# A change to a kernel

A Trainium2 kernel in raw Bass. Each change is traced through the code before it is run; then its result is given, and at the end why.

## The inputs

The reference program's inputs, by name, type and shape:

~~~text
x: float32 [4, 1024, 1024]
ctx_1024: float32 [4, 1024, 512]
L0_attn_w_qkv: float32 [1024, 3072]
L0_attn_w_out: float32 [1024, 1024]
L0_xattn_Wq: float32 [128, 512]
L0_xattn_bq: float32 [128]
L0_xattn_Wk: float32 [128, 512]
L0_xattn_bk: float32 [128]
L0_ffn_select_weight: float32 [8, 1024, 8]
L0_ffn_select_mean_diff: float32 [8, 1024]
L0_ffn_imp_center: float32 [8]
L0_ffn_imp_slope: float32 [8]
L0_ffn_lora_update: float32 [8, 1024, 8]
L0_ffn_lora_degen: float32 [8, 1024, 8]
L0_ffn_bias_w: float32 [8, 1024]
L0_ffn_debias_w: float32 [8, 1024]
~~~

## The kernel

This version passes the check below. Parts that the changes do not touch are left out, as marked.

~~~python
from contextlib import ExitStack
import concourse.bass as bass
from concourse import mybir
F32 = mybir.dt.float32
F32R = mybir.dt.float32r
BF16 = mybir.dt.bfloat16
F16 = mybir.dt.float16
I32 = mybir.dt.int32
ALU = mybir.AluOpType
ACT = mybir.ActivationFunctionType
AX_X = mybir.AxisListType.X
P = 128
BATCH, SEQ, DM = 4, 1024, 1024
HEADS, HD = 16, 64
PAIRS = HEADS // 2
TB = SEQ // P
KC = DM // P
CTX, CD = 512, 128
CC = CTX // P
CQ = SEQ // 4
EXPERTS, SEL, LOW = 8, 8, 8
FW = EXPERTS * SEL + EXPERTS * LOW + EXPERTS
GK = EXPERTS * LOW + EXPERTS
HALF = 512
EPS = 1e-5
PARTS = 4
# ... lines 27 to 35 left out
DVE_BODY = """
    X0 L70- L71- CL21 R0 X1 L00 L01 X2 R1 WL2+ L10 R2 X3 CL00+ L11 R3 OL1- X4 L20 L21 L30 L31 R4 CL01+
    X5 L40 L41 R5 WL0++ CL10+ L50 X6 OL0 L51 R6 CL11+ L60 L61 X7 WL1++ R7 CL20+
"""
ACT_BODY = """
    E00 E01 CH21 E10 E11 E20 E21 CH00+ E30 E31 OH1- E40 E41 CH01+ E50 E51 CH10+ OH0 E60 E61 CH11+ E70 E71
    CH20+
"""
POOL_BODY = """
# ... lines 45 to 84 stand in the diff
    SC3 P200+ P201+ P202+ P203+ P210+ P211+ P212+ P213+ S0+ S1+
"""
DVE_START = """
    AB0+ AB1+ CS SR00 SR01 AL0+ AB2+ SR02 AL1+ AB3+ SR03 AL2+ AB4+ SR04 AL3+ AB5+ SR05 AL4+ AB6+ SR06 AL5+ AB7+
    SR07 AL6+ AL7+ SC1 WL0+ SR10 SR11 SR12 CL00+ SR13 SR14 SR15 CL01+ SR16 SR17 SC2 WL1+ SR20 SR21 SR22 CL10+
    SR23 SR24 SR25 CL11+ SR26 SR27 SC3 WL2+ WL0++ CL20+ CL21+ WL1++
"""
ACT_START = """
    AX0+ AX1+ AX2+ AX3+ AX4+ AX5+ AX6+ AX7+ CH00+ CH01+ CH10+ CH11+ CH20+ CH21+
"""
POOL_START = """
    AS0+ AS1+ AH0+ AH1+ AS2+ AH2+ AS3+ AH3+ AS4+ AH4+ AS5+ AH5+ AS6+ AH6+ AS7+ AH7+ WH0+ WH1+ WH2+ WH0++ WH1++
"""
# ... lines 98 to 105 stand in the diff
        name = word.rstrip("+-")
        kind = name.rstrip("0123456789")
        order.append((kind, tuple(int(c) for c in name[len(kind):]), word.count("+") - word.count("-")))
    return order
def decoder_layer(nc, x, w_qkv, w_out, ctx_t, w_ctx, b_ctx, w_ffn, v_ffn, w_up, center, slope, out):
    es = ExitStack()
    with es:
        def sem(name):
            return es.enter_context(nc.semaphore(name))
        def sems(names):
            return [sem(n) for n in names.split()]
# ... lines 117 to 129 left out
        bias_c = sb(es, "bias_c", [P, 2])
        tile_max = sb(es, "tile_max", [P, 40])
        part_max = sb(es, "part_max", [P, 8])
        whole_max = sb(es, "whole_max", [P, 8])
# ... lines 134 to 136 left out
        up_w = sb(es, "up_w", [P, 8])
        back = sb(es, "back", [P, 4])
        sc, c_out, c_ffn, c_ffn2 = (back[:, i:i + 1] for i in range(4))
# ... lines 140 to 150 left out
        xt, wo = r1, r1
        o16 = r2[:, :].rearrange("p (t s k q) -> p t s k q", t=TB, s=2, k=KC)
        x1 = r2[:, :].bitcast(F32).rearrange("p (t d) -> p t d", t=TB)
# ... lines 154 to 167 left out
        cn = xh1 = probs0[:, :].bitcast(F16).rearrange("p (s h d) -> p s h d", s=2, h=2)
        with ExitStack() as s1:
# ... lines 170 to 172 left out
            g1 = sb(s1, "g1", [P, 8])
            low_h = sb(s1, "low_h", [P, GK])
# ... lines 175 to 187 stand in the diff
            wc_lo = sb(s2, "wc_lo", [P, 2, CC, CD], F32R)
        w16 = sb(es, "w16", [P, 3, 2, KC, P], F16)
        with ExitStack() as s3:
            qk_hi = sb(s3, "qk_hi", [P, 2, SEQ], F32R)
            qk_lo = sb(s3, "qk_lo", [P, 2, SEQ], F32R)
        with ExitStack() as s4:
            ffn_raw = sb(s4, "ffn_raw", [P, KC, FW])
            vec_raw = sb(s4, "vec_raw", [P, KC, 2 * EXPERTS])
            ffn_prod = sb(s4, "ffn_prod", [P, KC, FW])
            up_raw = sb(s4, "up_raw", [GK, DM])
# ... lines 198 to 216 stand in the diff
        t_in = [sem(f"t_in{s}") for s in range(2)]
        m_ok, oh_ok, o_ok = sems("m_ok oh_ok o_ok")
        a_in = [sem(f"a_in{s}") for s in range(2)]
        xt_in = [sem(f"xt_in{s}") for s in range(2)]
        a_bn, a_mv, a_ve, a_rs, a_sh, a_xn, a_hi, a_lo = sems("a_bn a_mv a_ve a_rs a_sh a_xn a_hi a_lo")
        b_bn, b_mv, b_ve, b_rs, b_sh, b_xn, b_hi, b_lo, t2_in = sems("b_bn b_mv b_ve b_rs b_sh b_xn b_hi b_lo t2_in")
        d_bn, d_mv, d_ve, d_rs, d_sh, d_xn, d_hi, d_lo, t3_in = sems("d_bn d_mv d_ve d_rs d_sh d_xn d_hi d_lo t3_in")
        k_in, kh_ok, kl_ok, j_in, jh_ok, j_ok, g_mm, qh_ok, ql_ok = sems(
            "k_in kh_ok kl_ok j_in jh_ok j_ok g_mm qh_ok ql_ok")
        n_mm, n_peak, n_low, ce_ok, n_den, n_r, n_hi, n_lo = sems("n_mm n_peak n_low ce_ok n_den n_r n_hi n_lo")
        at_in = [sem(f"at_in{s}") for s in range(2)]
        xr_in = [sem(f"xr_in{s}") for s in range(2)]
        out_mm, x1_ok, xm_ok, x2_ok = sems("out_mm x1_ok xm_ok x2_ok")
        f_mm, f_step, f_z, f_e, f_w, f_g, f_x, l_turn, lt_ok, ll_ok, u_mm, y_ok, y_out = sems(
            "f_mm f_step f_z f_e f_w f_g f_x l_turn lt_ok ll_ok u_mm y_ok y_out")
        bodies = {e: steps(t) for e, t in zip("PE DVE ACT POOL SP".split(),
                                              (PE_BODY, DVE_BODY, ACT_BODY, POOL_BODY, SP_BODY))}
        tails = {e: steps(t) for e, t in zip("PE DVE ACT POOL SP".split(),
# ... lines 235 to 241 stand in the diff
                    attend(kind, args, off - 1)
                else:
                    rest(kind, args, 0)
            for n in range(BATCH * PAIRS):
                b, p = divmod(n, PAIRS)
                for kind, args, off in (tails if p == PAIRS - 1 else bodies)[engine]:
                    if kind in OF_PAIR:
                        m = n + off
                        if p == 0 and off == 0 and kind in ("CH", "CL"):
                            continue
                        if m // PAIRS == b or p == PAIRS - 1 and 0 <= m < BATCH * PAIRS:
# ... lines 253 to 264 stand in the diff
            return slice(h * HALF, (h + 1) * HALF)
        def block_of(t):
            return slice(t * P, (t + 1) * P)
        def scores(q):
            base = HALF * (q % 2) if q < PARTS else 0
# ... lines 270 to 275 stand in the diff
            at0 = (2 * j + s) * width
            return pn[:, q % 2, at0:at0 + width]
        def probs_part(q, j, width):
            return probs[q % 2][:, j * SEQ:j * SEQ + width]
        def room(q):
            g, i = divmod(q, PARTS)
# ... lines 282 to 285 left out
        def keys_of(g, j, s, kb):
            q, a = max(kb, PARTS * g), 2 * j + s
            at0, step = room(q)
            return bass.AP(pt.tensor, pt.offset + (at0 + a * (q + 1) + kb) * P,
                           [pt.ap[0], [(step + a) * P, PARTS * g + PARTS - q], [1, P]])
        def heads_out(g, s, p):
            return o16[:, PARTS * g:PARTS * g + PARTS, s, p, :]
        def heads_bank(g):
            return ps_o[:, g, :].rearrange("p (t q) -> p t q", q=P)
        with nc.Block() as block:
            @block.sync
            def _(sp):
                def attend(kind, a, n):
# ... lines 299 to 310 stand in the diff
                        if q >= PARTS + 2:
                            sp.wait_ge(m_ok, 2 * n + 1)
                        elif q < PARTS and n > 0:
                            sp.wait_ge(m_ok, 2 * n)
                            if n % PAIRS == 0:
                                sp.wait_ge(xm_ok, n)
                        sp.dma_start_transpose(turned(q), pn[:, q % 2, 0:4 * (q + 1) * P]).then_inc(t_in[q % 2], 16)
                    elif kind == "V":
                        sp.wait_ge(c_ok, 6 * n + 6)
# ... lines 320 to 323 left out
                def constants():
# ... lines 325 to 327 left out
                    sp.dma_start(center_b[:, :], center.broadcast_to([P, EXPERTS])).then_inc(set_in, 16)
                    sp.dma_start(slope_b[:, :], slope.broadcast_to([P, EXPERTS])).then_inc(set_in, 16)
                    sp.dma_start(bias_c[:, :], b_ctx).then_inc(set_in, 16)
                def rest(kind, a, b):
                    if kind == "SI":
                        j, i = a
                        if j < 3:
                            s = 8 * j + i
                            if s >= 16:
                                sp.wait_ge(scan_ok, s - 15)
# ... lines 338 to 346 stand in the diff
                        return
                    i, = a if a else (0,)
# ... lines 349 to 355 left out
                    elif kind == "AT":
# ... lines 357 to 359 left out
                        sp.dma_start_transpose(xt[:, :, :, :].rearrange("p s k q -> p (s k) q")[:, :, block_of(i)],
                                               xh1[:, T % 2, :, :].rearrange("p s d -> p (s d)")
# ... lines 362 to 371 stand in the diff
                    elif kind == "JI":
                        if i > 0:
                            sp.wait_ge(j_ok, 4 * b + i)
                        else:
                            sp.wait_ge(v_in, 16 * PAIRS * (b + 1))
                        sp.dma_start(ctx_raw[:, :, :], ctx_t[b, :, :, i * CQ:(i + 1) * CQ]).then_inc(j_in, 16)
# ... lines 378 to 385 stand in the diff
                        sp.wait_ge(m_ok, 2 * PAIRS * (b + 1))
                        sp.dma_start_transpose(at[:, :, :, :].rearrange("p s k q -> p (s k) q")[:, :, block_of(i)],
# ... lines 388 to 401 left out
                    elif kind == "YO":
                        sp.wait_ge(y_ok, T + 1)
                        sp.dma_start(out[b, i], x1[:, i, :]).then_inc(y_out, 16)
# ... lines 405 to 408 left out
            def _(pe):
                def three(ps, lhs, rhs, ks, start=True, stop=True):
                    for k in ks:
                        (lh, ll), (rh, rl) = lhs(k), rhs(k)
                        pe.matmul(ps, lh, rh, start=start and k == ks[0], stop=False)
                        pe.matmul(ps, lh, rl, start=False, stop=False)
                        mm = pe.matmul(ps, ll, rh, start=False, stop=stop and k == ks[-1])
                    return mm
                def attend(kind, a, n):
                    b, p = divmod(n, PAIRS)
                    if kind == "P":
                        t, h, part = a
                        m = 6 * n + 2 * t + h
                        if part == 0:
# ... lines 423 to 429 stand in the diff
                                if b > 0:
                                    pe.wait_ge(x2_ok, TB * b)
                            if p == 1 and t == 0 and b > 0:
                                pe.wait_ge(y_ok, TB * b)
                        mm = three(proj_bank(n, h), lambda c: (w16[:, t, 0, c, :], w16[:, t, 1, c, :]),
                                   lambda c: (xt[:, 0, c, half(h)], xt[:, 1, c, half(h)]),
                                   [2 * part, 2 * part + 1], part == 0, part == PARTS - 1)
                        if part == PARTS - 1:
                            mm.then_inc(part_ok, 1)
                    elif kind == "S":
                        q, = a
                        if q == 0:
                            pe.wait_ge(c_ok, 6 * n + (6 if p == 0 else 4))
# ... lines 443 to 457 left out
                        for j in range(2):
                            mm = pe.matmul(ps_s[:, j, to.stop - P:to.stop], ident_bf[:, :], mask_bf[:, :],
                                           start=False, stop=True, skip_group_check=True)
                        mm.then_inc(s_ok, 1)
                    elif kind == "M":
# ... lines 463 to 465 left out
                        pe.wait_ge(v_in, 16 * (n + 1))
                        if n > 0:
# ... lines 468 to 473 stand in the diff
                                for j in range(2):
                                    mm = pe.matmul(ps_o[rows(j), g, c:HALF], vn[:, n % 2, vs, kb, rows(j)],
                                                   keys_of(g, j, s, kb), start=kb == 0 and vs == 0 and s == 0,
                                                   stop=kb == PARTS * g + PARTS - 1 and vs == 1)
                        mm.then_inc(m_ok, 1)
                def constants():
                    pe.wait_ge(set_prod, 1)
                    pe.wait_ge(set_cst, 1)
                    for k in range(KC):
                        mm = pe.matmul(ps_p[:, 0, 0:FW], ones[:, :], ffn_prod[:, k, :], start=k == 0, stop=k == KC - 1)
                    mm.then_inc(set_mm, 1)
                def rest(kind, a, b):
                    if kind == "SC":
                        j, = a
# ... lines 488 to 498 stand in the diff
                        constants()
                        return
                    i, h = a if len(a) == 2 else (a[0], 0)
                    T = TB * b + i
                    if kind == "G":
# ... lines 504 to 518 stand in the diff
                            mm = three(ps_p[:, t, :], lambda c: (qk_hi[:, 0, block_of(i)], qk_lo[:, 0, block_of(i)]),
                                       lambda c: (qk_hi[:, 1, half(t)], qk_lo[:, 1, half(t)]), [0])
                        mm.then_inc(n_mm, 1)
# ... lines 522 to 534 stand in the diff
                    elif kind == "Z":
                        if h == 0:
# ... lines 537 to 540 left out
                            if i < 2:
                                pe.wait_ge(x1_ok, TB * b + 7 + i)
                            else:
                                pe.wait_ge(x2_ok, T - 1)
                        mm = three(ps_s[:, i % 2, half(h)], lambda c: (t2[:, i % 2, 0, c, :], t2[:, i % 2, 1, c, :]),
                                   lambda c: (at[:, 0, c, half(h)], at[:, 1, c, half(h)]), list(range(KC)))
                        if h == 1:
                            mm.then_inc(xm_ok, 1)
                    elif kind == "F":
# ... lines 550 to 552 left out
                        three(ps_o[:, 0, 0:FW], lambda c: (t3[:, i % 2, 0, c, :], t3[:, i % 2, 1, c, :]),
                              lambda c: (ffn16[:, 0, c, :], ffn16[:, 1, c, :]), list(range(KC))).then_inc(f_mm, 1)
                    elif kind == "D":
# ... lines 556 to 558 left out
                        pe.transpose(ps_o[0:GK, 1, 0:P], low_h[:, :], ident[:, :]).then_inc(l_turn, 1)
                    elif kind == "U":
# ... lines 561 to 565 left out
                        for t in range(2):
                            mm = three(ps_p[:, t, :], lambda c: (lt_hi[:, :], lt_lo[:, :]),
                                       lambda c: (up_hi[:, half(t)], up_lo[:, half(t)]), [0])
                        mm.then_inc(u_mm, 1)
                walk("PE", attend, rest)
            @block.scalar
            def _(act):
                def attend(kind, a, n):
                    b, p = divmod(n, PAIRS)
                    if kind == "CH":
                        t, h = a
                        m = 6 * n + 2 * t + h
                        act.wait_ge(part_ok, m + 1)
# ... lines 579 to 589 left out
                    elif kind == "E":
# ... lines 591 to 593 left out
                        if Q >= 2:
                            act.wait_ge(l_ok, 2 * Q - 3 + j)
# ... lines 596 to 603 left out
                    elif kind == "OH":
# ... lines 605 to 608 left out
                        if n == 0:
                            act.wait_ge(scan_ok, 24)
                        act.activation(heads_out(g, 0, p), heads_bank(g), ACT.Copy, scale=O_OUT).then_inc(oh_ok, 1)
                def rest(kind, a, b):
# ... lines 613 to 618 left out
                    elif kind == "KH":
                        act.wait_ge(k_in, 16 * (b + 1))
                        act.activation(wc_hi[:, :, :, :], wc_raw[:, :, :, :], ACT.Copy).then_inc(kh_ok, 1)
                    elif kind == "JH":
                        act.wait_ge(j_in, 16 * (4 * b + i + 1))
                        if i > 0:
                            act.wait_ge(g_mm, 8 * b + 2 * i)
                        else:
# ... lines 627 to 635 stand in the diff
                        if i < 2:
                            act.wait_ge(s_ok, TB * PAIRS * (b + 1))
                        else:
                            act.wait_ge(n_lo, T - 1)
                        act.activation(c_probs[:, i % 2, :], ps_p[:, :, :].rearrange("p h d -> p (h d)"), ACT.Exp,
                                       bias=c_low[:, i:i + 1], scale=1.0, accum_out=c_den[:, i:i + 1]).then_inc(ce_ok, 1)
                    elif kind == "LX":
# ... lines 643 to 645 left out
                        else:
                            for s in range(2):
                                act.wait_ge(t_in[s], 16 * 4 * PAIRS * (b + 1))
# ... lines 649 to 661 left out
                    elif kind == "WHI":
# ... lines 663 to 665 left out
                        act.activation(lt_hi[:, :], ps_o[0:GK, 1, 0:P], ACT.Copy).then_inc(lt_ok, 1)
                walk("ACT", attend, rest)
            @block.vector
            def _(dve):
                def pair_rest(to, bank, scale, rounded, ok):
                    dve.scalar_tensor_tensor(out=to, in0=bank, scalar=scale, in1=rounded, op0=ALU.mult,
                                             op1=ALU.subtract).then_inc(ok, 1)
                def stats(src, bn, mv, T, ok_bn, ok_mv):
                    for h in range(2):
                        ins = dve.bn_stats(bn[:, T % 2, h, :], src[:, half(h)])
# ... lines 676 to 678 left out
                def attend(kind, a, n):
                    b, p = divmod(n, PAIRS)
# ... lines 681 to 686 stand in the diff
                    elif kind == "CL":
                        t, h = a
                        dve.wait_ge(ch_ok, 6 * n + 2 * t + h + 1)
                        if t < 2:
                            hi, lo = (qk_part(n, t, s, half(h)) for s in range(2))
                        else:
                            hi, lo = (vt16[:, s, half(h)] for s in range(2))
                        pair_rest(lo, proj_bank(n, h), Q_OUT, hi, c_ok)
                    elif kind == "X":
# ... lines 696 to 716 left out
                    elif kind == "L":
# ... lines 718 to 720 left out
                        pair_rest(pn_part(q, j, 1, w), probs_part(q, j, w), rden[:, n % 2, i:i + 1],
                                  pn_part(q, j, 0, w), l_ok)
                    elif kind == "OL":
                        g, = a
                        dve.wait_ge(oh_ok, 2 * n + g + 1)
                        pair_rest(heads_out(g, 1, p), heads_bank(g), O_OUT, heads_out(g, 0, p), o_ok)
# ... lines 727 to 743 stand in the diff
                    scale_step(dve.reciprocal(inverse[:, c], power[:, c]), 5 * j + 4)
                    dve.tensor_scalar(up_w[:, c], inverse[:, c], 2.0 ** 13, None, ALU.mult).then_inc(sc_ok, 1)
# ... lines 746 to 750 left out
                    elif j == 4:
                        dve.tensor_scalar(c_out, power[:, 3:4], power[:, 4:5], 2.0 ** -17, ALU.mult, ALU.mult)
# ... lines 753 to 795 left out
                def gate_choice(T, i):
# ... lines 797 to 810 left out
                    dve.scalar_tensor_tensor(out=x1[:, i, :], in0=xn3[:, i % 2, :], scalar=g1[:, 4:5], in1=x1[:, i, :],
                                             op0=ALU.mult, op1=ALU.add).then_inc(f_x, 1)
                def rest(kind, a, b):
                    if kind == "SR":
                        j, i = a
                        s = 8 * j + i
                        if j < 3:
# ... lines 818 to 831 stand in the diff
                        constants()
                    elif kind == "AB":
                        dve.wait_ge(a_in[T % 2], 16 * (T // 2 + 1))
                        stats(x_in[:, T % 2, :], bn1, mv1[:, i, :], T, a_bn, a_mv)
                    elif kind == "AL":
                        dve.wait_ge(a_hi, T + 1)
# ... lines 838 to 845 stand in the diff
                                          ALU.subtract).then_inc(kl_ok, 1)
                    elif kind == "JL":
                        dve.wait_ge(jh_ok, 4 * b + i + 1)
# ... lines 849 to 858 stand in the diff
                        c = slice(i, i + 1)
                        dve.wait_ge(n_mm, T + 1)
                        dve.tensor_reduce(c_peak[:, c], ps_p[:, :, :].rearrange("p h d -> p (h d)"), AX_X,
# ... lines 862 to 870 left out
                    elif kind == "CLO":
                        dve.wait_ge(n_hi, T + 1)
                        pair_rest(cn[:, i % 2, 1, :], c_probs[:, i % 2, :], c_rden[:, i:i + 1], cn[:, i % 2, 0, :], n_lo)
# ... lines 874 to 880 stand in the diff
                        stats(x1[:, i, :], bn2, mv2[:, i, :], T, b_bn, b_mv)
# ... lines 882 to 884 left out
                    elif kind == "XB":
                        dve.wait_ge(xm_ok, T + 1)
                        dve.scalar_tensor_tensor(out=x1[:, i, :], in0=ps_s[:, i % 2, :], scalar=1.0 / (UP_X * UP_A),
                                                 in1=x1[:, i, :], op0=ALU.mult, op1=ALU.add).then_inc(x2_ok, 1)
# ... lines 889 to 891 left out
                    elif kind == "TL":
                        dve.wait_ge(d_hi, T + 1)
                        dve.tensor_tensor(xh3[:, 1, :], xn3[:, i % 2, :], xh3[:, 0, :], ALU.subtract).then_inc(d_lo, 1)
# ... lines 895 to 909 left out
            def _(pool):
                def rounded(to, src, scale, ok):
                    pool.tensor_scalar(to, src, scale, 1.0, ALU.mult, ALU.mult).then_inc(ok, 1)
# ... lines 913 to 919 left out
                def attend(kind, a, n):
                    b, p = divmod(n, PAIRS)
# ... lines 922 to 934 stand in the diff
                        q, j = a
# ... lines 936 to 941 left out
                        rounded(pn_part(q, j, 0, w), probs_part(q, j, w), rden[:, n % 2, i:i + 1], h_ok)
                def rest(kind, a, b):
                    i, = a
                    T = TB * b + i
                    if kind == "AS":
                        sigma(T, mv1[:, i, :], ve1[:, i:i + 1], rs1[:, i:i + 1], sh1[:, i:i + 1], a_mv, a_ve, a_rs, a_sh)
                    elif kind == "AH":
                        pool.wait_ge(a_xn, T + 1)
                        if T >= 2:
                            pool.wait_ge(xt_in[T % 2], 16 * (T // 2))
                        if i < 2 and b > 0:
                            for s in range(2):
# ... lines 954 to 964 stand in the diff
                            pool.wait_ge(l_ok, 2 * TB * PAIRS * (b + 1))
                        else:
                            pool.wait_ge(at_in[i % 2], 16 * (T // 2))
                        rounded(cn[:, i % 2, 0, :], c_probs[:, i % 2, :], c_rden[:, i:i + 1], n_hi)
                    elif kind == "LS":
                        sigma(T, mv2[:, i, :], ve2[:, i:i + 1], rs2[:, i:i + 1], sh2[:, i:i + 1], b_mv, b_ve, b_rs, b_sh)
                    elif kind == "LH":
                        pool.wait_ge(b_xn, T + 1)
                        if T > 0:
                            pool.wait_ge(t2_in, 16 * T)
                        rounded(xh2[:, 0, :], xn2, 1.0, b_hi)
                    elif kind == "TS":
                        sigma(T, mv3[:, i, :], ve3[:, i:i + 1], rs3[:, i:i + 1], sh3[:, i:i + 1], d_mv, d_ve, d_rs, d_sh)
                    elif kind == "TH":
                        pool.wait_ge(d_xn, T + 1)
                        if T > 0:
                            pool.wait_ge(t3_in, 16 * T)
                        rounded(xh3[:, 0, :], xn3[:, i % 2, :], 1.0, d_hi)
# ... lines 983 to 997 left out
                pool.wait_ge(sc_ok, 1)
# ... lines 999 to 1001 left out
def kernel(x, ctx_1024, L0_attn_w_qkv, L0_attn_w_out, L0_xattn_Wq, L0_xattn_bq, L0_xattn_Wk, L0_xattn_bk,
# ... lines 1003 to 1027 left out
    args = [nc.dram_tensor(f"in_{n}", a.shape, mybir.dt.from_np(a.dtype), kind="ExternalInput").ap()
# ... lines 1029 to 1033 left out
~~~

## The check

Each version is built for the chip and then run in the instruction-level simulator with its race detector on. The run must end, and the outputs must be finite and agree with the reference within bounds. A version can fail by a data race, a semaphore race, a deadlock, NaN or inf, wrong values, a read of memory that it has not written, or a refusal by the build. The simulator fills memory that was never written with NaN and refuses most reads of bytes that still belong to an earlier tile.

## Change 1, to the kernel above

~~~diff
--- before.py
+++ after.py
@@ -45,40 +45,41 @@
     WH2+ H00 H01 H10 H11 H20 H21 H30 H31 H40 H41 WH0++ H50 H51 H60 H61 WH1++ H70 H71
 """
 SP_BODY = """
-    T0 T1 WI1++ T2 T3 WI2++ T4 T5 WI0+++ T6 T7 V+
+    WD2+ T0 T1 WS2+ WI1++ T2 T3 WI2++ T4 WD0++ T5 WS0++ WI0+++ T6 WS1++ WD1++ T7 V+
 """
 PE_TAIL = """
-    S2 S3 SC4 M1- S4 G0 S5 G1 M0 S6 G2 S7 G3 N0 N1 N2 M1 N3 B00 B01 B10 B11 B20 B21 B30 B31 N4 B40 B41 N5 B50 N6
-    B51 N7 B60 B61 B70 B71 Z00 Z01 Z10 Z11 Z20 F0 Z21 Z30 D0 Z31 U0 F1 Z40 Z41 D1 F2 Z50 U1 Z51 D2 F3 Z60 U2
+    S2 S3 M1- S4 G0 S5 M0 S6 B00 G1 S7 B01 G2 B10 G3 B11 M1 B20 N0 B21 N1 B30 N2 B31 N3 B40 N4 B41 N5 B50 N6 B51 N7
+    B60 B61 B70 B71 Z00 Z01 Z10 Z11 Z20 F0 Z21 Z30 D0 Z31 U0 F1 Z40 Z41 D1 F2 Z50 U1 Z51 D2 F3 Z60 U2
     D3 F4 Z61 U3 D4 Z70 U4 F5 Z71 D5 F6 P000+ P001+ P002+ P003+ U5 P010+ P011+ P012+ P013+ D6 P100+ P101+
     P102+ P103+ U6 F7 P110+ P111+ P112+ P113+ P200+ P201+ D7 P202+ P203+ P210+ U7 P211+ P212+ P213+ S0+ S1+
 """
 DVE_TAIL = """
-    X0 L70- L71- CL21 R0 X1 L00 L01 X2 R1 L10 R2 X3 SC4 L11 VL0 VL1 R3 KL JL0 OL1- L20 L21 X4 VL2 QL0 JL1 L30
-    L31 VL3 R4 L40 L41 VL4 QL1 JL2 X5 VL5 R5 X6 OL0 L50 L51 VL6 QL2 JL3 R6 X7 VL7 QL3 L60 L61 CX0 R7
-    CR0 L70 L71 CX1 CLO0 CR1 CX2 CLO1 CR2 OL1 CX3 CR3 CLO2 CLO3 RA0 LB0 LL0 RA1 LB1 LL1 RA2 LB2 RA3 LB3
-    WL0+ CX4 CR4 CLO4 RA4 LB4 WL1+ CX5 CR5 CLO5 CX6 CR6 CLO6 RA5 WL2+ CX7 LB5 CR7 CLO7 RA6 LB6 AB0+ AB1+ AL0+ RA7 LB7 AL1+
+    X0 L70- L71- CL21 R0 X1 L00 L01 X2 R1 L10 L11 KL R2 X3 JL0 L20 L21 R3 OL1- X4 L30 L31 R4 QL0 JL1 X5 L40 L41
+    R5 OL0 X6 QL1 JL2 L50 L51 R6 X7 L60 L61 QL2 JL3 R7 RA0 L70 L71 QL3 RA1 LB0 OL1 CX0 LL0 LB1 CR0 RA2 CX1 CLO0
+    LL1 LB2 CR1 CX2 CLO1 CR2 RA3 CX3 CLO2 LB3 CR3 CX4 CLO3 CR4 RA4 CX5 CLO4 LB4 CR5 CX6 CLO5 CR6 RA5 CX7 CLO6 LB5
+    CR7 CLO7 RA6 LB6 AB0+ AB1+ AL0+ RA7 LB7 AL1+
     AB2+ XB0 TB0 LL2 AL2+ AB3+ TL0 LL3 XB1 TB1 AL3+ AB4+ GA0 GB0 TL1 LL4 XB2 TB2 AL4+ AB5+ WLO0 GA1 TL2 GB1
     LL5 XB3 TB3 Y0 AL5+ AB6+ WLO1 GA2 TL3 GB2 LL6 XB4 TB4 Y1 AL6+ AB7+ WLO2 GA3 TL4 GB3 LL7 XB5 TB5 Y2 AL7+
     WLO3 GA4 TL5 GB4 XB6 Y3 TB6 WLO4 GA5 TL6 GB5 Y4 XB7 WLO5 TB7 GA6 GB6 Y5 TL7 CL00+ CL01+ WLO6 GA7 CL10+
-    GB7 Y6 CL11+ WL0++ CL20+ WLO7 Y7 CL21+ WL1++
+    GB7 Y6 CL11+ CL20+ WLO7 Y7 CL21+
 """
 ACT_TAIL = """
-    E00 E01 CH21 E10 E11 E20 E21 KH JH0 E30 E31 OH1- QH0 JH1 E40 E41 QH1 JH2 E50 E51 OH0 E60 E61 QH2 JH3 E70
-    E71 QH3 CE0 CE1 CE2 OH1 CE3 LX0 LX1 LX2 CE4 CE5 CE6 CE7 AX0+ AX1+ AX2+ TX0 LX3 AX3+ TX1
+    E00 E01 CH21 E10 E11 KH E20 E21 JH0 E30 E31 OH1- E40 E41 QH0 JH1 E50 E51 OH0 E60 E61 QH1 JH2 E70 E71 QH2 JH3
+    QH3 LX0 OH1 CE0 LX1 CE1 CE2 CE3 LX2 CE4 CE5 CE6 CE7 AX0+ AX1+ AX2+ TX0 LX3 AX3+ TX1
     LX4 AX4+ GE0 TX2 WHI0 LX5 AX5+ GE1 TX3 WHI1 LX6 AX6+ GE2 TX4 WHI2 LX7 AX7+ GE3 TX5 WHI3 GE4 TX6 WHI4
     GE5 WHI5 TX7 GE6 CH00+ CH01+ WHI6 CH10+ GE7 CH11+ CH20+ WHI7 CH21+
 """
 POOL_TAIL = """
-    H00 H01 H10 H11 H20 H21 VH0 VH1 H30 H31 VH2 VH3 H40 H41 VH4 VH5 H50 H51 VH6 VH7 H60 H61 H70 H71 CHI0 CHI1 CHI2 CHI3 LS0 LH0 LS1 LH1 LS2 LS3 WH0+ CHI4 LS4 WH1+ CHI5 CHI6 WH2+ LS5 CHI7 LS6 AS0+ AS1+ AH0+ LS7
+    H00 H01 H10 H11 H20 H21 H30 H31 H40 H41 H50 H51 H60 H61 H70 H71 LS0 LH0 CHI0 LS1 CHI1 LH1 LS2 CHI2 CHI3 LS3
+    CHI4 CHI5 LS4 CHI6 LS5 CHI7 LS6 AS0+ AS1+ AH0+ LS7
     AH1+ AS2+ LH2 AH2+ TS0 AS3+ TH0 LH3 AH3+ TS1 AS4+ TH1 LH4 AH4+ TS2 AS5+ TH2 LH5 AH5+ TS3 AS6+ TH3 LH6
-    AH6+ TS4 AS7+ TH4 LH7 AH7+ TS5 TH5 TS6 TH6 TS7 TH7 WH0++ WH1++
+    AH6+ TS4 AS7+ TH4 LH7 AH7+ TS5 TH5 TS6 TH6 TS7 TH7
 """
 SP_TAIL = """
-    VI0 VI1 T0 KI JI0 T1 T2 JI1 VI2 T3 VI3 JI2 VI4 T4 VI5 JI3 VI6 T5 VI7
-    T6 T7 RI0 RI1 WI0+ WI1+     CT0 CT1 CT2 CT3 LT0 LT1 RI2 RI3 RI4 WI2+ CT4 RI5 CT5 CT6 RI6 CT7 RI7 AI0+ AI1+ AI2+ AT0+ AT1+ AI3+ LT2 AT2+
+    OI0 KI JI0 T0 OI1 T1 OI2 T2 JI1 T3 OI3 T4 JI2 RI0 RI1 T5 JI3 T6 T7 WD0+ WD1+ WD2+ RI2 RI3 CT0 LT0 CT1 RI4
+    LT1 RI5 CT2 CT3 RI6 CT4 CT5 RI7 CT6 CT7 AI0+ AI1+ AI2+ AT0+ AT1+ AI3+ LT2 AT2+
     TT0 AI4+ LT3 AT3+ TT1 AI5+ LT4 AT4+ AI6+ TT2 LT5 YO0 AT5+ AI7+ TT3 LT6 YO1 AT6+ TT4 LT7 YO2 AT7+ TT5
-    YO3 TT6 YO4 TT7 WI0++ YO5 WI1++ YO6 WI2++ YO7 V+ WI0+++
+    YO3 TT6 YO4 TT7 YO5 WD0++ YO6 WD1++ YO7 V+
 """
 PE_START = """
     CS SC0 SC1 P000+ P001+ P002+ P003+ P010+ P011+ P012+ P013+ SC2 P100+ P101+ P102+ P103+ P110+ P111+ P112+ P113+
@@ -98,8 +99,19 @@
 SP_START = """
     AI0+ AI1+ CS SI00 SI01 SI02 AI2+ AT0+ SI03 AI3+ AT1+ SI04 AI4+ AT2+ SI05 AI5+ AT3+ SI06 AI6+ AT4+ SI07 AI7+ AT5+
     WI0+ SI10 SI11 AT6+ AT7+ SI12 SI13 SI14 SI15 SI16 SI17 WI1+ SI20 SI21 SI22 SI23 SI24 SI25 SI26 SI27 WI2+
-    WI0++ WI1++ V+ WI2++ WI0+++
-"""
+    WS0+ WI0++ WS1+ WI1++ WS2+ WI2++ WS0++ V+ WI0+++ WS1++
+"""
+ONCE = {
+    ("SP", 0, "T1"): "SI30 SI31 SI32 SI33", ("DVE", 0, "R6"): "SR30 SR31 SR32 SR33",
+    ("SP", 1, "T1"): "SI34 SI35 SI36 SI37", ("DVE", 1, "R6"): "SR34 SR35 SR36 SR37",
+    ("DVE", 2, "R1"): "SM4", ("PE", 2, "M0"): "SC4", ("DVE", 2, "R6"): "SC4",
+}
+for pair in range(3, 7):
+    u, v = 2 * pair - 6, 2 * pair - 5
+    ONCE["SP", pair, "T1"] = f"VI{u} VI{v}"
+    ONCE["POOL", pair, "H31"] = f"VH{u} VH{v}"
+    ONCE["DVE", pair, "R4"] = f"VL{u} VL{v}"
+    ONCE["SP", pair, "T5"] = f"VS{u} VS{v}"
 def steps(text):
     order = []
     for word in text.split():
@@ -175,13 +187,13 @@
             lt_hi = sb(s1, "lt_hi", [GK, P], F32R)
             lt_lo = sb(s1, "lt_lo", [GK, P], F32R)
         probs1 = sb(es, "probs1", [P, 2 * SEQ])
-        x_res = probs1[:, :].rearrange("p (s d) -> p s d", s=2)
         probs = [probs0, probs1]
         pn = sb(es, "pn", [P, 2, 4 * SEQ], F16)
         xn2 = pn[:, 0, 0:2 * SEQ].bitcast(F32)
         xh2 = pn[:, 0, 2 * SEQ:4 * SEQ].rearrange("p (h d) -> p h d", h=2)
         t2 = pn[:, 1, :].rearrange("p (s h k t) -> p s h k t", s=2, h=2, k=KC)
         w_raw = sb(es, "w_raw", [P, 2, KC * P])
+        x_res = w_raw
         with ExitStack() as s2:
             wc_raw = sb(s2, "wc_raw", [P, 2, CC, CD])
             wc_hi = sb(s2, "wc_hi", [P, 2, CC, CD], F32R)
@@ -198,19 +210,27 @@
             ones = sb(s4, "ones", [P, P])
         xn3 = sb(es, "xn3", [P, 2, DM])
         t3 = sb(es, "t3", [P, 2, 2, KC, P], F16)
-        wo_scan = xn3
+        wo_raw = xn3
+        wo16 = t3[:, :, :, :, :].rearrange("p i s k t -> p i s (k t)")
+        wo_scan = [xn3[:, 0, :], xn3[:, 1, :]] + [
+            t3[:, i, :, :, :].rearrange("p s k t -> p (s k t)").bitcast(F32) for i in range(2)]
+        w_pairs = nc.dram_tensor("w_pairs", (3 * PAIRS, P, 2 * KC * P), F16).ap()
+        wo_pairs = nc.dram_tensor("wo_pairs", (P, 2, KC, DM), F16).ap()
         ps_s = es.enter_context(nc.psum_tensor("ps_s", [P, 2, DM], F32))
         ps_p = es.enter_context(nc.psum_tensor("ps_p", [P, 2, HALF], F32))
         ps_o = es.enter_context(nc.psum_tensor("ps_o", [P, 2, HALF], F32))
         set_in, set_cst, set_prod, set_mm, set_split, set_hi = sems(
             "set_in set_cst set_prod set_mm set_split set_hi")
         scan_in = [sem(f"scan_in{s}") for s in range(16)]
-        wo_scan_in = [sem(f"wo_scan_in{s}") for s in range(2)]
+        wo_scan_in = [sem(f"wo_scan_in{s}") for s in range(4)]
         scan_ok, sc_part, sc_turn, sc_step, sc_ok = sems(
             "scan_ok sc_part sc_turn sc_step sc_ok")
         w_in = [sem(f"w_in{s}") for s in range(2)]
         wo_in = [sem(f"wo_in{s}") for s in range(2)]
-        wh_ok, w_ok, woh_ok, wo_ok = sems("wh_ok w_ok woh_ok wo_ok")
+        wh_ok, w_ok, woh_ok, wo_ok, wo_ld = sems("wh_ok w_ok woh_ok wo_ok wo_ld")
+        w_st = [sem(f"w_st{t}") for t in range(3)]
+        w_ld = [sem(f"w_ld{t}") for t in range(3)]
+        wo_st = [sem(f"wo_st{s}") for s in range(2)]
         part_ok, ch_ok, c_ok, v_in = sems("part_ok ch_ok c_ok v_in")
         s_ok, peak_ok, low_ok, e_ok, den_ok, r_ok, h_ok, l_ok = sems(
             "s_ok peak_ok low_ok e_ok den_ok r_ok h_ok l_ok")
@@ -235,7 +255,7 @@
                                              (PE_TAIL, DVE_TAIL, ACT_TAIL, POOL_TAIL, SP_TAIL))}
         starts = {e: steps(t) for e, t in zip("PE DVE ACT POOL SP".split(),
                                               (PE_START, DVE_START, ACT_START, POOL_START, SP_START))}
-        OF_PAIR = set("WI WH WL P CH CL V S X E H L T R M OH OL".split())
+        OF_PAIR = set("WI WD WS WH WL P CH CL V S X E H L T R M OH OL".split())
         def walk(engine, attend, rest):
             for kind, args, off in starts[engine]:
                 if kind in OF_PAIR:
@@ -253,12 +273,9 @@
                             attend(kind, args, m)
                     elif b + off < BATCH:
                         rest(kind, args, b + off)
-                    if n < PAIRS // 2 and (kind, args) in (("T", (1,)), ("R", (3,))):
-                        for i in (2 * n, 2 * n + 1):
-                            if engine == "SP":
-                                rest("SI", (3, i), 0)
-                            elif engine == "DVE":
-                                rest("SR", (3, i), 0)
+                    if off == 0:
+                        for once, which, _ in steps(ONCE.get((engine, n, kind + "".join(map(str, args))), "")):
+                            rest(once, which, 0)
         def rows(j):
             return slice(HD * j, HD * j + HD)
         def half(h):
@@ -270,6 +287,12 @@
             return slice(base, base + (q + 1) * P)
         def proj_bank(n, h):
             return ps_s[:, 0, half(h)] if n % PAIRS == 0 else ps_p[:, h, :]
+        def scale_bank(j):
+            return ps_p[:, 0, 0:P] if j < 4 else ps_o[:, 1, 0:P]
+        def ctx_bank(t):
+            return ps_o[:, 1, t * CQ:(t + 1) * CQ]
+        def out_bank(i):
+            return ps_p[:, :, :].rearrange("p h d -> p (h d)") if i < 2 else ps_s[:, i % 2, :]
         def qk_part(n, t, s, cols):
             return qk16[n % 2][:, (2 * t + s) * SEQ + cols.start:(2 * t + s) * SEQ + cols.stop]
         def pn_part(q, j, s, width):
@@ -299,12 +322,30 @@
                     if kind == "WI":
                         t, = a
                         k = 3 * n + t
+                        if n >= PAIRS:
+                            return
                         if k >= 2:
                             sp.wait_ge(w_ok, k - 1)
-                        if n % PAIRS == 0 and n > 0 and t < 2:
-                            sp.wait_ge(wo_ok, n)
-                        sp.dma_start(w_raw[:, k % 2, :], w_qkv[3 * (n % PAIRS) + t].rearrange("p u c d -> p (u c d)")
+                        sp.dma_start(w_raw[:, k % 2, :], w_qkv[k].rearrange("p u c d -> p (u c d)")
                                      ).then_inc(w_in[k % 2], 16)
+                    elif kind == "WS":
+                        t, = a
+                        if n < PAIRS:
+                            sp.wait_ge(w_ok, 3 * n + t + 1)
+                            sp.dma_start(w_pairs[3 * n + t], w16[:, t, :, :, :].rearrange("p s c d -> p (s c d)")
+                                         ).then_inc(w_st[t], 16)
+                    elif kind == "WD":
+                        t, = a
+                        if n < PAIRS:
+                            return
+                        if n == PAIRS:
+                            sp.wait_ge(w_st[t], 16 * PAIRS)
+                        if n % PAIRS == 0:
+                            sp.wait_ge(g_mm, n)
+                        else:
+                            sp.wait_ge(part_ok, 6 * (n - 1) + 2 * t + 2)
+                        sp.dma_start(w16[:, t, :, :, :].rearrange("p s c d -> p (s c d)"), w_pairs[3 * (n % PAIRS) + t]
+                                     ).then_inc(w_ld[t], 16)
                     elif kind == "T":
                         q, = a
                         sp.wait_ge(l_ok, 2 * (TB * n + q) + 2)
@@ -338,9 +379,9 @@
                             sp.dma_start(scan[s // 8 % 2][:, s % 8, :], w_qkv[3 * i + j].rearrange("p u c d -> p (u c d)")
                                          ).then_inc(scan_in[s % 16], 16)
                         else:
-                            if i >= 2:
-                                sp.wait_ge(scan_ok, 24 + i - 1)
-                            sp.dma_start(wo_scan[:, i % 2, :], w_out[i]).then_inc(wo_scan_in[i % 2], 16)
+                            if i >= 4:
+                                sp.wait_ge(scan_ok, 24 + i - 3)
+                            sp.dma_start(wo_scan[i % 4], w_out[i]).then_inc(wo_scan_in[i % 4], 16)
                         return
                     if kind == "CS":
                         constants()
@@ -362,10 +403,21 @@
                                                ).then_inc(xt_in[T % 2], 16)
                     elif kind == "VI":
                         if i < 2:
-                            sp.wait_ge(w_ok, 3 * PAIRS * (b + 1))
-                        else:
-                            sp.wait_ge(wo_ok, T - 1)
-                        sp.dma_start(w_raw[:, i % 2, :], w_out[i]).then_inc(wo_in[i % 2], 16)
+                            sp.wait_ge(scan_ok, 32)
+                        else:
+                            sp.wait_ge(wo_ok, i - 1)
+                        sp.dma_start(wo_raw[:, i % 2, :], w_out[i]).then_inc(wo_in[i % 2], 16)
+                    elif kind == "VS":
+                        sp.wait_ge(wo_ok, i + 1)
+                        sp.dma_start(wo_pairs[:, :, i, :], wo16[:, i % 2, :, :]).then_inc(wo_st[i % 2], 16)
+                    elif kind == "OI":
+                        sp.wait_ge(part_ok, 6 * PAIRS * (b + 1))
+                        if b == 0:
+                            for s in range(2):
+                                sp.wait_ge(wo_st[s], 64)
+                        sp.dma_start(wo[:, :, 2 * i:2 * i + 2, :].rearrange("p s k d -> p s (k d)"),
+                                     wo_pairs[:, :, 2 * i:2 * i + 2, :].rearrange("p s k d -> p s (k d)")
+                                     ).then_inc(wo_ld, 16)
                     elif kind == "KI":
                         sp.wait_ge(part_ok, 6 * PAIRS * (b + 1))
                         sp.dma_start(wc_raw[:, :, :, :], w_ctx).then_inc(k_in, 16)
@@ -378,8 +430,10 @@
                     elif kind == "RI":
                         if i >= 2:
                             sp.wait_ge(x1_ok, T - 1)
-                        else:
-                            sp.wait_ge(l_ok, 2 * TB * PAIRS * (b + 1))
+                        elif b == 0:
+                            sp.wait_ge(w_ok, 3 * PAIRS)
+                        else:
+                            sp.wait_ge(x1_ok, TB * b)
                         sp.dma_start(x_res[:, i % 2, :], x[b, i]).then_inc(xr_in[i % 2], 16)
                     elif kind == "CT":
                         sp.wait_ge(n_lo, T + 1)
@@ -423,7 +477,10 @@
                             if m >= 2:
                                 pe.wait_ge(c_ok, m - 1)
                             if h == 0:
-                                pe.wait_ge(w_ok, 3 * n + t + 1)
+                                if n < PAIRS:
+                                    pe.wait_ge(w_ok, 3 * n + t + 1)
+                                else:
+                                    pe.wait_ge(w_ld[t], 16 * (n - PAIRS + 1))
                             if p == 0 and t == 0:
                                 for s in range(2):
                                     pe.wait_ge(xt_in[s], 16 * (4 * b + 2 * h + 2))
@@ -468,6 +525,10 @@
                             pe.wait_ge(o_ok, 2 * n + g - 1)
                         if p == 0 and b > 0:
                             pe.wait_ge(f_g if g == 0 else ll_ok, TB * b)
+                        if n == 2 and g == 1:
+                            pe.wait_ge(sc_ok, 5)
+                        if p == PAIRS - 1 and g == 1:
+                            pe.wait_ge(ql_ok, 8 * b + 8)
                         for kb in range(PARTS * g + PARTS):
                             c = max(kb - PARTS * g, 0) * P
                             for vs, s in ((0, 0), (0, 1), (1, 0)):
@@ -488,11 +549,11 @@
                         if b > 0:
                             return
                         if j == 4:
-                            pe.wait_ge(c_ok, 6 * PAIRS)
+                            pe.wait_ge(o_ok, 4)
                         pe.wait_ge(sc_part, j + 1)
                         if j == 0:
                             pe.wait_ge(set_cst, 2)
-                        pe.transpose(ps_p[:, 0, 0:P], part_max[:, j:j + 1].broadcast_to([P, P]),
+                        pe.transpose(scale_bank(j), part_max[:, j:j + 1].broadcast_to([P, P]),
                                      ident[:, :]).then_inc(sc_turn, 1)
                         return
                     if kind == "CS":
@@ -504,15 +565,16 @@
                         pe.wait_ge(j_ok, 4 * b + i + 1)
                         if i == 0:
                             pe.wait_ge(kl_ok, b + 1)
-                            pe.wait_ge(c_ok, 6 * PAIRS * (b + 1))
+                            pe.wait_ge(o_ok, 2 * PAIRS * (b + 1) - 2)
                         else:
                             pe.wait_ge(ql_ok, 8 * b + 2 * i)
                         for t in range(2):
-                            three(ps_p[:, t, 0:CQ], lambda c: (wc_hi[:, t, c, :], wc_lo[:, t, c, :]),
+                            three(ctx_bank(t), lambda c: (wc_hi[:, t, c, :], wc_lo[:, t, c, :]),
                                   lambda c: (ctx_hi[:, c, :], ctx_lo[:, c, :]), list(range(CC))).then_inc(g_mm, 1)
                     elif kind == "N":
                         if i == 0:
                             pe.wait_ge(ql_ok, 8 * b + 8)
+                            pe.wait_ge(x1_ok, TB * b + 2)
                         else:
                             pe.wait_ge(ce_ok, T)
                         for t in range(2):
@@ -522,13 +584,18 @@
                     elif kind == "B":
                         if h == 0:
                             if i == 0:
-                                pe.wait_ge(o_ok, 2 * PAIRS * (b + 1))
-                                pe.wait_ge(wo_ok, KC * (b + 1))
-                            if i < 2:
+                                pe.wait_ge(o_ok, 2 * PAIRS * (b + 1) - 1)
+                                pe.wait_ge(wo_ld, 64 * (b + 1))
+                                pe.wait_ge(c_ok, 6 * PAIRS * (b + 1))
+                            elif i == 1:
+                                pe.wait_ge(x1_ok, T)
+                            elif i < 4:
                                 pe.wait_ge(e_ok, 2 * TB * PAIRS * (b + 1))
                             else:
                                 pe.wait_ge(x1_ok, T - 1)
-                        mm = three(ps_s[:, i % 2, half(h)], lambda c: (o16[:, i, 0, c, :], o16[:, i, 1, c, :]),
+                            if i == PARTS:
+                                pe.wait_ge(o_ok, 2 * PAIRS * (b + 1))
+                        mm = three(out_bank(i)[:, half(h)], lambda c: (o16[:, i, 0, c, :], o16[:, i, 1, c, :]),
                                    lambda c: (wo[:, 0, c, half(h)], wo[:, 1, c, half(h)]), list(range(KC)))
                         if h == 1:
                             mm.then_inc(out_mm, 1)
@@ -627,9 +694,11 @@
                             act.wait_ge(s_ok, TB * (PAIRS * (b + 1) - 1))
                         act.activation(ctx_hi[:, :, :], ctx_raw[:, :, :], ACT.Copy).then_inc(jh_ok, 1)
                     elif kind == "QH":
+                        act.wait_ge(g_mm, 8 * b + 2 * i + 2)
+                        if b == 0 and i == 0:
+                            act.wait_ge(wo_ok, KC)
                         for t in range(2):
-                            act.wait_ge(g_mm, 8 * b + 2 * i + t + 1)
-                            act.activation(qk_hi[:, t, i * CQ:(i + 1) * CQ], ps_p[:, t, 0:CQ], ACT.Identity,
+                            act.activation(qk_hi[:, t, i * CQ:(i + 1) * CQ], ctx_bank(t), ACT.Identity,
                                            bias=bias_c[:, t:t + 1], scale=1.0).then_inc(qh_ok, 1)
                     elif kind == "CE":
                         act.wait_ge(n_low, T + 1)
@@ -681,6 +750,8 @@
                     if kind == "WL":
                         t, = a
                         k = 3 * n + t
+                        if n >= PAIRS:
+                            return
                         dve.wait_ge(wh_ok, k + 1)
                         pair_rest(w16[:, t, 1, :, :].rearrange("p c d -> p (c d)"), w_raw[:, k % 2, :],
                                   up_w[:, t + 1:t + 2], w16[:, t, 0, :, :].rearrange("p c d -> p (c d)"), w_ok)
@@ -727,17 +798,19 @@
                 def scale_step(ins, count):
                     ins.then_inc(sc_step, 1)
                     dve.wait_ge(sc_step, count)
+                def group_max(j):
+                    dve.wait_ge(scan_ok, 8 * j)
+                    dve.tensor_reduce(part_max[:, j:j + 1], tile_max[:, 8 * j - 8:8 * j], AX_X,
+                                      ALU.max).then_inc(sc_part, 1)
                 def scale(j):
-                    if 1 <= j:
-                        dve.wait_ge(scan_ok, 8 * j)
-                        dve.tensor_reduce(part_max[:, j:j + 1], tile_max[:, 8 * j - 8:8 * j], AX_X,
-                                          ALU.max).then_inc(sc_part, 1)
-                    else:
+                    if 1 <= j < 4:
+                        group_max(j)
+                    elif j == 0:
                         dve.tensor_reduce(part_max[:, 0:1], ffn_raw[:, :, :].rearrange("p k c -> p (k c)"), AX_X, ALU.max,
                                           apply_absolute_value=True).then_inc(sc_part, 1)
                     c = slice(j, j + 1)
                     dve.wait_ge(sc_turn, j + 1)
-                    scale_step(dve.tensor_reduce(whole_max[:, c], ps_p[:, 0, 0:P], AX_X, ALU.max), 5 * j + 1)
+                    scale_step(dve.tensor_reduce(whole_max[:, c], scale_bank(j), AX_X, ALU.max), 5 * j + 1)
                     scale_step(dve.tensor_scalar(least_max[:, c], whole_max[:, c], LEAST, None, ALU.max), 5 * j + 2)
                     scale_step(dve.tensor_scalar(power[:, c].bitcast(I32), least_max[:, c].bitcast(I32), 0x7F800000, None,
                                                  ALU.bitwise_and), 5 * j + 3)
@@ -818,14 +891,16 @@
                             dve.wait_ge(scan_in[s % 16], 16 * (s // 16 + 1))
                             src = scan[s // 8 % 2][:, s % 8, :]
                         else:
-                            dve.wait_ge(wo_scan_in[i % 2], 16 * (i // 2 + 1))
-                            src = wo_scan[:, i % 2, :]
+                            dve.wait_ge(wo_scan_in[i % 4], 16 * (i // 4 + 1))
+                            src = wo_scan[i % 4]
                         dve.tensor_reduce(tile_max[:, s:s + 1], src, AX_X, ALU.max,
                                           apply_absolute_value=True).then_inc(scan_ok, 1)
                         return
                     i, = a if a else (0,)
                     T = TB * b + i
-                    if kind == "SC":
+                    if kind == "SM":
+                        group_max(i)
+                    elif kind == "SC":
                         if b == 0:
                             scale(i)
                     elif kind == "CS":
@@ -838,8 +913,8 @@
                         dve.tensor_tensor(xh1[:, T % 2, 1, :], x_in[:, T % 2, :], xh1[:, T % 2, 0, :],
                                           ALU.subtract).then_inc(a_lo, 1)
                     elif kind == "VL":
-                        dve.wait_ge(woh_ok, T + 1)
-                        pair_rest(wo[:, 1, i, :], w_raw[:, i % 2, :], up_w[:, 4:5], wo[:, 0, i, :], wo_ok)
+                        dve.wait_ge(woh_ok, i + 1)
+                        pair_rest(wo16[:, i % 2, 1, :], wo_raw[:, i % 2, :], up_w[:, 4:5], wo16[:, i % 2, 0, :], wo_ok)
                     elif kind == "KL":
                         dve.wait_ge(kh_ok, b + 1)
                         dve.tensor_tensor(wc_lo[:, :, :, :], wc_raw[:, :, :, :], wc_hi[:, :, :, :].bitcast(F32),
@@ -849,10 +924,13 @@
                         dve.tensor_tensor(ctx_lo[:, :, :], ctx_raw[:, :, :], ctx_hi[:, :, :].bitcast(F32),
                                           ALU.subtract).then_inc(j_ok, 1)
                     elif kind == "QL":
+                        if b == 0 and i == 0:
+                            for s in range(2):
+                                dve.wait_ge(wo_st[s], 64)
                         for t in range(2):
                             r = slice(i * CQ, (i + 1) * CQ)
                             dve.wait_ge(qh_ok, 8 * b + 2 * i + t + 1)
-                            dve.scalar_tensor_tensor(out=qk_lo[:, t, r], in0=ps_p[:, t, 0:CQ], scalar=bias_c[:, t:t + 1],
+                            dve.scalar_tensor_tensor(out=qk_lo[:, t, r], in0=ctx_bank(t), scalar=bias_c[:, t:t + 1],
                                                      in1=qk_hi[:, t, r].bitcast(F32), op0=ALU.add,
                                                      op1=ALU.subtract).then_inc(ql_ok, 1)
                     elif kind == "CX":
@@ -874,7 +952,7 @@
                     elif kind == "RA":
                         dve.wait_ge(out_mm, T + 1)
                         dve.wait_ge(xr_in[i % 2], 16 * (T // 2 + 1))
-                        dve.scalar_tensor_tensor(out=x1[:, i, :], in0=ps_s[:, i % 2, :], scalar=c_out, in1=x_res[:, i % 2, :],
+                        dve.scalar_tensor_tensor(out=x1[:, i, :], in0=out_bank(i), scalar=c_out, in1=x_res[:, i % 2, :],
                                                  op0=ALU.mult, op1=ALU.add).then_inc(x1_ok, 1)
                     elif kind == "LB":
                         dve.wait_ge(x1_ok, T + 1)
@@ -922,13 +1000,14 @@
                     if kind == "WH":
                         t, = a
                         k = 3 * n + t
+                        if n >= PAIRS:
+                            return
                         pool.wait_ge(w_in[k % 2], 16 * (k // 2 + 1))
                         if n == 0:
                             pool.wait_ge(sc_ok, t + 2)
-                        if k >= 3:
+                        else:
                             pool.wait_ge(part_ok, 2 * k - 4)
-                        if p == 0 and b > 0:
-                            pool.wait_ge(g_mm, 8 * b)
+                            pool.wait_ge(w_st[t], 16 * n)
                         rounded(w16[:, t, 0, :, :].rearrange("p c d -> p (c d)"), w_raw[:, k % 2, :], up_w[:, t + 1:t + 2],
                                 wh_ok)
                     elif kind == "H":
@@ -954,11 +1033,12 @@
                                 pool.wait_ge(at_in[s], 16 * 4 * b)
                         rounded(xh1[:, T % 2, 0, :], x_in[:, T % 2, :], 1.0, a_hi)
                     elif kind == "VH":
-                        pool.wait_ge(wo_in[i % 2], 16 * (T // 2 + 1))
+                        pool.wait_ge(wo_in[i % 2], 16 * (i // 2 + 1))
                         if i == 0:
-                            pool.wait_ge(part_ok, 6 * PAIRS * (b + 1))
                             pool.wait_ge(sc_ok, 5)
-                        rounded(wo[:, 0, i, :], w_raw[:, i % 2, :], up_w[:, 4:5], woh_ok)
+                        if i >= 2:
+                            pool.wait_ge(wo_st[i % 2], 16 * (i // 2))
+                        rounded(wo16[:, i % 2, 0, :], wo_raw[:, i % 2, :], up_w[:, 4:5], woh_ok)
                     elif kind == "CHI":
                         pool.wait_ge(n_r, T + 1)
                         if i < 2:
~~~

### Trace

1. The diff, in order.
- Orders: SP bodies gain `WD` and `WS`. PE, DVE, ACT, POOL and SP tails are reshuffled: `B` interleaved with `G`/`N`, and `RA`/`LB`/`LL` with `CX`/`CR`/`CLO`.
- `ONCE`: places SI3x, SR3x, SM4, SC4, VI, VH, VL and VS in pairs 0 to 6 of batch 0.
- Buffers: `x_res = w_raw`; `wo_raw = xn3`; `wo16` on `t3`; four `wo_scan` slots; DRAM `w_pairs`, `wo_pairs`.
- Semaphores: `wo_scan_in` grows to four; new `w_st`, `w_ld`, `wo_st`, `wo_ld`.
- PSUM: `scale_bank(4)` and `ctx_bank` move to `ps_o[:,1]`; `out_bank(0)` and `out_bank(1)` are `ps_p`.
- WI, WH, WL stop at n = 8. WS stores w16, WD reloads it, VS and OI do the same for wo.
- Waits change in WI, WH, SI, SR, RI, P, M, SC, G, N, B, QH, QL, VI, VH and VL.

2. Scan and scale 4. `SI` for i = 4 waits `scan_ok` 25, which frees slot 0. i = 7 waits 28, which frees slot 3. The reader waits `16 * (i // 4 + 1)`, so 16 then 32. `SM4` in pair 2 waits scan_ok 32. PE `SC4` waits `o_ok` 4, given by `OL1-` of pair 2, which stands before `SC4` on DVE. M1 of pair 2 waits `sc_ok` 5 before rewriting ps_o bank 1. These close.

3. Weight stores. WS0 of pair 0 gives w_st[0] = 16. WH for n = 1 waits 16, and WH for n = 7 waits 112. WD at n = 8 waits 128, WD at n = 9 waits part_ok 50 for t = 0, and n = 16 waits g_mm 16. P at n = 8 waits w_ld 16 and at n = 15 waits 128. The values match, and WD at n = 8 covers every DRAM row of its t.

4. Does anything order the last WS against the tensors laid over w16? `w16` is 3*2*8*128*2 = 12288 bytes, and wc_raw is 4096 bytes in storage released before w16 is allocated. `KI` waits only `part_ok` 48 and then writes wc_raw by DMA. The WS0 store of pair 7 raises w_st[0] to 128, and no wait for 128 precedes KI; it comes at `WD0+`, later in the tail. Both are SP DMAs. The Trainium skill's page on DMA says that on one engine's queue a later completed descriptor implies that the earlier one has finished reading, and that nothing orders the different engines. This is a possible race. The store was issued two pairs earlier, so a real overlap is unlikely.

5. wo path. VI0 waits scan_ok 32, and VH0 waits wo_in 16 and sc_ok 5. VH2 waits wo_st[0] 16, given by VS0 at T5 of pair 3. VL is at R4, before that T5 needs it. OI waits wo_st 64 on both slots (four stores each), and B waits wo_ld 64, the full sum of four DMAs. QH0 waits wo_ok 8 before overlaying xn3, and QL0 waits wo_st before overlaying t3. Closed.

6. `ctx_bank`. Both t halves lie in the 2 KiB bank ps_o[:,1], columns 0:256 and 256:512. The second group's start clears bits only, after the first group is finished, so the data stay. QH waits g_mm 2i+2, so PE is clear. QH then raises qh_ok after t = 0 and reads t = 1, while DVE QL at `qh_ok, 8*b + 2*i + 1` reads t = 0 from the same bank. The Trainium skill's PSUM page counts a ScalarE read with a VectorE read of one bank and quadrant as a collision. Whether the checker counts two reads is not shown. This is a second possible fault of kind B.

7. Out-projection banks. B0 waits c_ok 48, o_ok 15 and wo_ld 64. B1 waits x1_ok 1, since RA0 frees ps_p. N0 waits x1_ok 2. B2 and B3 wait e_ok, and B4 waits x1_ok 3 and o_ok 16. x1[:, i] covers the 4096 bytes of o16[:, i], which among the B steps only B of i reads. Closed.

8. Tail through the last T of batch 0. PE: `M0 S6 B00 G1 S7 B01 G2 B10 G3 B11 M1`. DVE: `QL2 JL3 R7 RA0 L70 L71 QL3 RA1 LB0 OL1`. B10 needs RA0, which stands before QL3. G3 needs QL2 and JL3, both before RA0. M1 needs QL3. OH1 on ACT follows LX0, which needs LB0, and LB0 stands before OL1. No cycle here.

9. Next, the interleaving of the cross-attention with the second normalization. DVE runs `CX0 LL0 LB1 CR0 RA2 CX1 CLO0 LL1 LB2 CR1 CX2`. POOL runs `LS0 LH0 CHI0 LS1 CHI1 LH1`. ACT runs `LX0 OH1 CE0 LX1 CE1`.
- i = 0: LL0 uses LH0, which POOL runs before CHI0. CR0 follows, then CHI0. This trip completes.
- i = 1: CX1 and CLO0 pass. ACT LX1 and CE1 can pass, and POOL LS1 passes on LB1. DVE then stands at LL1.

10. What does LL1 need? `LH` writes `xh2[:, 0, :]` and gives `b_hi`. LL is the low part, parallel to the shown `TL` (`dve.wait_ge(d_hi, T + 1)`) and `AL` (`a_hi, T + 1`). LL's own lines are left out, but xh2's high half for T = 1 must exist first, so b_hi 2 is needed. POOL reaches LH1 only after CHI1, whose printed line is `pool.wait_ge(n_r, T + 1)`, so n_r 2. The reciprocal of tile 1 belongs to CR1 by name and by its place after CE; those lines too are left out. On DVE, CR1 stands after LL1.

11. Could another instruction give n_r 2 or b_hi 2? CX1 precedes the exponential, so it cannot supply the reciprocal of the sum. CLO0 waits n_hi 1. LH1 occurs once in the tail. The old tail ran CHI0 to CHI3 before LS0 on POOL, and CR0 to CR3 before LL0 on DVE, so it had no such crossing. The cycle is LL1 (DVE) -> LH1 -> CHI1 (POOL) -> CR1 -> LL1 (DVE). Both queues are in order, so neither side moves. It arises in batch 0 on every schedule.

12. Remaining place: RI. RI0 at b = 0 waits w_ok 24, after which w_raw has no reader, and at b > 0 it waits x1_ok 8b. Closed.

13. Weighing. The missing w_st wait before KI and the shared-bank reads of QH and QL come earlier in the program, but each depends on timing or on what the detector counts. The LL1/CHI1 crossing is certain on every schedule and stops batch 0. The forecast is a hang.

Verdict before the run: it deadlocks (chance of passing: 6 in 100).

### Result

The version failed with a data race.

~~~text
PsumBankConflict: PSUM bank conflict (core 0): DVE READ(ps_o) and the earlier Activation READ(ps_o) both use PSUM bank 7, partitions 0-31, and nothing orders them: the earlier instruction is Activation instruction #196 and engine DVE is only synchronized with Activation instructions through #195.
Prior Instruction I-18018 : ACT Activation out=[dt.float32r@qk_hi_set+1024:[[2048, 128], [1, 256]]] in=[dt.float32@ps_o_set+768:[[1024, 128], [1, 256]], dt.float32@bias_c_set+1:[[2, 128], [1, 1]], 1, 0] func=ActivationFunctionType.Identity  update:S[qh_ok]++1
Current Instruction I-21531 : DVE TensorScalarPtr wait:S[qh_ok]>=1 out=[dt.float32r@qk_lo_set:[[2048, 128], [1, 256]]] in=[dt.float32@ps_o_set+512:[[1024, 128], [1, 256]], dt.float32@bias_c_set:[[2, 128], [1, 1]], dt.float32@qk_hi_set:[[2048, 128], [1, 256]]] op0=AluOpType.add reverse0=False op1=AluOpType.subtract reverse1=False apply_transpose=False is_tensor_scalar_addr=False is_scalar_tensor_tensor=True is_tensor_tensor_scan=False negate_second_output=False  update:S[ql_ok]++1
~~~

## Trying a fix

Step 6 found this: bank 7 is `ps_o[:, 1]`, read by `QH0` at t = 1 (#196, column 768) and `QL0` at t = 0, released by `qh_ok` 1. `QL` must await both increments. Step 11's cycle also needs `LH1` before `CHI1`.

~~~diff
--- before.py
+++ after.py
@@ -71,5 +71,5 @@
 """
 POOL_TAIL = """
-    H00 H01 H10 H11 H20 H21 H30 H31 H40 H41 H50 H51 H60 H61 H70 H71 LS0 LH0 CHI0 LS1 CHI1 LH1 LS2 CHI2 CHI3 LS3
+    H00 H01 H10 H11 H20 H21 H30 H31 H40 H41 H50 H51 H60 H61 H70 H71 LS0 LH0 CHI0 LS1 LH1 CHI1 LS2 CHI2 CHI3 LS3
     CHI4 CHI5 LS4 CHI6 LS5 CHI7 LS6 AS0+ AS1+ AH0+ LS7
     AH1+ AS2+ LH2 AH2+ TS0 AS3+ TH0 LH3 AH3+ TS1 AS4+ TH1 LH4 AH4+ TS2 AS5+ TH2 LH5 AH5+ TS3 AS6+ TH3 LH6
@@ -930,5 +930,5 @@
                         for t in range(2):
                             r = slice(i * CQ, (i + 1) * CQ)
-                            dve.wait_ge(qh_ok, 8 * b + 2 * i + t + 1)
+                            dve.wait_ge(qh_ok, 8 * b + 2 * i + 2)
                             dve.scalar_tensor_tensor(out=qk_lo[:, t, r], in0=ctx_bank(t), scalar=bias_c[:, t:t + 1],
                                                      in1=qk_hi[:, t, r].bitcast(F32), op0=ALU.add,
~~~

Both ScalarE reads now precede both VectorE reads; the next `G` already waits for `ql_ok`, so no new cycle appears. `LH1` needs `LX1` and `t2_in` 16, which follows `CLO0` through `CT0` and `LT0`, all ahead of `LL1`. `CHI1` can then await `CR1`. The remaining risk is an overlay whose waits lie in left-out lines, now met under the reordered tail and in later batches. Chance of passing: 72 in 100.

The patched version passed the check.

The run confirms the two hunks together; it was not run on a chip. The wait cures the fault: one bank and quadrant cannot serve both engines at once. It gives up overlapping `QL` at t = 0 with `QH` at t = 1. "Step 11's cycle also needs `LH1` before `CHI1`" is too strong: `CR1` before `LL1` in `DVE_TAIL` would also open it. That hunk, untested alone, rests on guessed `CR`, `LL` and `LT` lines and on `LX` lines of which some are left out.

## Why change 1 failed

The deciding rule is in the Trainium skill's PSUM page: two engines on one bank and quadrant at once collide, reads against reads included, even at different columns. Before the change `ps_p[:, t, 0:CQ]` gave each t a bank of its own, so one increment per t was enough. A chip would be harmed where the reads overlap: the same page reports `PSUM_COLLISION` and mostly wrong data for colliding readers.

The trace in hindsight. Step 6 had the real fault. Step 13 ranked it wrongly, as depending "on timing or on what the detector counts". A detector that works on ordering needs no overlap in time, so the report was certain once the simulator counts two reads, as the PSUM page does. `QL0` also stands far before `LL1` in `DVE_TAIL`, so it is met first.

The cycle of steps 9 to 11 is likely real, but no run showed it: the failing run stopped at the race, and the patched version moves `LH1` ahead of `CHI1`, so `LL1` can finish and `CR1` can follow.

Step 4 stopped too early, and the patched version keeps that code. `WS0++` of pair 5 precedes its `V+` on SP. `M` of pair 6 waits `v_in` 112, and T6 of pair 6 waits `m_ok` 13. So before `KI`, SP's waits already follow the completion of a later DMA. Within one ring a later packet's write comes after an earlier packet's read, so that likely closes the read of `w16`, if `V`, whose DMA line is left out, uses the same queue and engines.

To carry over. When two PSUM operands that had separate banks are packed into one, recheck every wait between two different engines among TensorE, ScalarE and VectorE by bank and quadrant, reads against reads included, and rank an unordered pair by where it is met, not by how likely the overlap seems.
